# A change to a kernel

A Trainium2 kernel in raw Bass. Each change is traced through the code before it is run; then its result is given, and at the end why.

## The inputs

The reference program's inputs, by name, type and shape:

~~~text
x: float32 [64, 64, 512]
itok_B_0_6: int32 [64]
L0_cond_W: float32 [512, 512]
L0_cond_A: float32 [8, 16, 512]
L0_cond_Bm: float32 [8, 512, 16]
L0_cond_scalings: float32 [8]
L0_ffn_Wsh_up: float32 [2, 512, 256]
L0_ffn_Wsh_down: float32 [2, 256, 512]
L0_ffn_Wrt_up: float32 [16, 512, 256]
L0_ffn_Wrt_down: float32 [16, 256, 512]
L0_ffn_W_router: float32 [512, 16]
~~~

## The kernel

This version passes the check below. Parts that the changes do not touch are left out, as marked.

~~~python
from contextlib import ExitStack
import concourse.bass as bass
from concourse import mybir
F32 = mybir.dt.float32
BF16 = mybir.dt.bfloat16
F16 = mybir.dt.float16
I32 = mybir.dt.int32
U32 = mybir.dt.uint32
ALU = mybir.AluOpType
ACT = mybir.ActivationFunctionType
AX_X = mybir.AxisListType.X
RMAX = bass.bass_isa.ReduceOp.max
P = 128
B, S, H = 64, 64, 512
TOK = B * S
HK = H // P
D = 256
DM = D // P
E_SH, E_RT = 2, 16
K_TOP = 2
N_AD, RANK = 8, 16
AR = N_AD * RANK
assert AR == P
CHUNK = 256
NT = CHUNK // P
NB = CHUNK // S
NC = TOK // CHUNK
TT = TOK // P
EM = E_SH * DM
EARLY = 6
LATE = NC - EARLY
NJ = (TOK * K_TOP + E_RT * (P - 1)) // P
NJ_2 = NJ // 2
NJ_ALL = NJ + 1
assert NJ % 2 == 1
GRP = 8
NG = TT // GRP * K_TOP
WU, WD = HK * D, DM * H
UP_HI, UP_LO, DN_HI, DN_LO = 0, WU, 2 * WU, 2 * WU + WD
WE = 2 * (WU + WD)
SPLITS = 2 * (E_RT + 1)
A_HALF = NC // 2
SCALED = SH_UP, SH_DN, RT_UP, RT_DN, C_EARLY, C_ALL = range(6)
SH_FIRST, SH_REST, ROUTED = range(3)
EXP_ONE = 1 << 23
TOP = 14
BIAS = 127
HEAD = 2 * (TOP + 1) + H.bit_length() - 1 - (TOP + 1)
assert EARLY == NC - EARLY - 4 and EARLY <= A_HALF and NC % 4 == 0 and NC == E_RT and EM == HK and NG == 8
def adaln_moe_kernel(nc, xT, x_rows, idx, WT, AT, BmT, scal, sh_up, sh_dn, rt_w, w_r, out):
    ctx = ExitStack()
    with ctx:
        def sb(name, shape, dt=F32):
            return ctx.enter_context(nc.sbuf_tensor(name, shape, dt))
        def sem(name):
            return ctx.enter_context(nc.semaphore(name))
        def sems(name, n=2):
            return [sem(f"{name}{s}") for s in range(n)]
        xc_dram = nc.dram_tensor("xc_dram", [TOK, H], F32, kind="Internal").ap()
        xcT_dram = nc.dram_tensor("xcT_dram", [NC, P, HK * CHUNK], F32, kind="Internal").ap()
        s_dram = nc.dram_tensor("s_dram", [TOK, H], F32, kind="Internal").ap()
        r_dram = nc.dram_tensor("r_dram", [NJ * P, H], F32, kind="Internal").ap()
        shw = sb("shw", [P, E_SH, WE], F16)
        rtw = sb("rtw", [P, E_RT + 1, WE], F16)
        def arrived(e):
            return rtw[:, bass.ds(e, 1), :].rearrange("p a n -> p (a n)").bitcast(F32)
        spare = rtw[:, E_RT, :].bitcast(F32)
        condT_in = spare[:, 0:HK * CHUNK]
        xres = spare[:, HK * CHUNK:].rearrange("p (t h) -> p t h", t=NT)
        act_in = [sb(f"act_in{s}", [P, HK, CHUNK]) for s in range(2)]
        rows = [sb(f"rows{s}", [P, NT, H]) for s in range(2)]
        hid = [sb(f"hid{s}", [P, HK, CHUNK]) for s in range(2)]
        xam = [sb(f"xam{s}", [P, CHUNK]) for s in range(2)]
        actT = [v[:].rearrange("p k t -> p (k t)").bitcast(F16).rearrange("p (a k t) -> p a k t", a=2, k=HK) for v in act_in]
        hidT = [v[:].rearrange("p k t -> p (k t)").bitcast(F16).rearrange("p (a k t) -> p a k t", a=2, k=EM) for v in hid]
        tmp = sb("tmp", [P, EM * CHUNK])
        mid = [tmp[:, s * D:(s + 1) * D] for s in range(2)]
        midT = [tmp[:, (2 + s) * D:(3 + s) * D].bitcast(F16).rearrange("p (a m t) -> p a m t", a=2, m=DM) for s in range(2)]
        region = sb("region", [P, HK * H + HK * AR + H + HK * E_RT])
        def carve(sizes):
            at, views = 0, []
            for shape, dt in sizes:
# ... lines 83 to 94 left out
                views.append(v)
            assert at <= HK * H + HK * AR + H + HK * E_RT
            return views
        wt, at_, bmt, wr = carve([((HK, H), F32), ((HK, AR), F32), ((H,), F32), ((HK, E_RT), F32)])
        acc0, acc1, pref = carve([((TT, E_RT), F32)] * 3)
        inv_bufs = carve([((GRP, P), F16), ((GRP, NJ_ALL), F16)] * 2)
        in_part, in_val = inv_bufs[0::2], inv_bufs[1::2]
# ... lines 102 to 124 left out
        mask = sb("mask", [P, B])
# ... lines 126 to 130 left out
        zsum = sb("zsum", [P, TT])
        gate = sb("gate", [P, K_TOP, TT])
        chosen = sb("chosen", [P, K_TOP, TT])
        oh = [sb(f"oh{r}", [P, TT, E_RT], BF16) for r in range(K_TOP)]
        oh_sum = sb("oh_sum", [P, TT, E_RT], BF16)
        cnt_i = sb("cnt_i", [P, E_RT], I32)
        tiles_i = sb("tiles_i", [P, E_RT], I32)
        tiles_f = sb("tiles_f", [P, E_RT])
        end_t = [sb(f"end_t{s}", [P, E_RT]) for s in range(2)]
        start_s = sb("start_s", [P, E_RT])
        pos_f = sb("pos_f", [P, K_TOP, TT])
        pos = sb("pos", [P, K_TOP, TT], I32)
        hi_i = sb("hi_i", [P, K_TOP, TT], I32)
        lo_i = sb("lo_i", [P, K_TOP, TT], I32)
        hi_f = sb("hi_f", [P, K_TOP, TT])
        lo_f = sb("lo_f", [P, K_TOP, TT])
        past = sb("past", [P, E_RT])
        tile_col = sb("tile_col", [P, 1])
        tile_e = sb("tile_e", [1, NJ_ALL // 2, 4], I32)
# ... lines 150 to 152 left out
        largest = sb("largest", [P, len(SCALED)])
# ... lines 154 to 156 left out
        scale = sb("scale", [P, len(SCALED)], I32)
        unscale = sb("unscale", [P, len(SCALED)], I32)
        un_up, to_mid, un_dn = sb("un_up", [P, 3]), sb("to_mid", [P, 3]), sb("un_dn", [P, 3])
        def col(v, n):
            return v[:, n:n + 1]
        slot_idx = [sb(f"slot_idx{s}", [P, 1], I32) for s in range(2)]
        row_idx = [sb(f"row_idx{s}", [P, K_TOP, NT], I32) for s in range(4)]
        bank = [ctx.enter_context(nc.psum_tensor(f"bank{i}", [P, 512], F32)) for i in range(8)]
        XA, COND, XPOSE, LOGIT = bank[0], bank[1:3], bank[3:5], bank[5]
        PRE, TOT, INV, TILE_E = bank[6], bank[7], bank[0], bank[5]
        UP, DOWN = bank[1:3], bank[3:5]
        R_XT, R_UP, R_MT, R_DN = [bank[0], bank[5]], bank[6:8], bank[2:0:-1], bank[3:5]
        w_adapters, w_mask, w_cond, w_shared = sem("w_adapters"), sem("w_mask"), sem("w_cond"), sem("w_shared")
        w_loaded = sems("w_loaded", 4)
        lot_max_ready, largest_ready, reduced, scale_ready, un_ready = (
            sem("lot_max_ready"), sem("largest_ready"), sem("reduced"), sem("scale_ready"), sem("un_ready"))
# ... lines 173 to 175 left out
        xgT_half, midT_half = sem("xgT_half"), sem("midT_half")
        iotas, masks, consts = sem("iotas"), sem("masks"), sem("consts")
        v_step = sem("v_step")
        act_loaded, act_used = sems("act_loaded"), sem("act_used")
        xa_ready, xam_ready = sem("xa_ready"), sem("xam_ready")
        cond_ready, rows_ready = sem("cond_ready"), sem("rows_ready")
        xpose_ready, condT_ready = sem("xpose_ready"), sem("condT_ready")
# ... lines 183 to 206 left out
        def flat(ap):
            return ap.rearrange("p k t -> p (k t)")
        def chunk_rows(dram, c):
            return dram[bass.ds(c * CHUNK, CHUNK), :].rearrange("(t p) h -> p t h", p=P)
        def chunk_T(dram, c):
            return dram[bass.ds(c, 1)].rearrange("a p n -> p (a n)")
        def tile_rows(dram, n):
            return dram[bass.ds(n * P, P), :]
        def early_condT(c):
            if c == 0:
                return tmp[:]
            return region[:, HK * H:HK * H + HK * CHUNK] if c % 2 == 0 and c < EARLY else condT_in
# ... lines 219 to 224 left out
        def by_block(v):
            return v.rearrange("p (k t) -> p k t", k=HK)
        @block.sync
        def _(sp):
            sp.dma_start(at_, AT).then_inc(w_adapters, 16)
            sp.dma_start(flat(act_in[0][:]), chunk_T(xT, 0)).then_inc(act_loaded[0], 16)
            sp.dma_start(sc_col[:], scal).then_inc(w_mask, 16)
            sp.dma_start(idx_b[:], idx.partition_broadcast(P)).then_inc(w_mask, 16)
            for dst, src in ((wt, WT), (bmt, BmT), (wr, w_r)):
                sp.dma_start(dst, src).then_inc(w_cond, 16)
            sp.dma_start(flat(act_in[1][:]), chunk_T(xT, 1)).then_inc(act_loaded[1], 16)
            sp.dma_start(arrived(0), sh_up).then_inc(w_shared, 16)
            sp.dma_start(spare, sh_dn).then_inc(w_shared, 16)
            for r in range(4):
                sp.dma_start(arrived(r + 1), rt_w[:, r, :]).then_inc(w_loaded[r], 16)
            def cond_chunk(i, s, more):
                c = 2 * i + s
                if more:
                    sp.wait_ge(act_used, c + 1)
                    sp.dma_start(flat(act_in[s][:]), chunk_T(xT, c + 2)).then_inc(act_loaded[s], 16)
                sp.wait_ge(rows_ready, NT * c + NT)
                sp.dma_start(chunk_rows(xc_dram, c), rows[s][:]).then_inc(rows_stored[s], 16)
                sp.wait_ge(condT_ready, NT * c + NT)
                sp.dma_start(chunk_T(xcT_dram, c), flat(hid[s][:])).then_inc(condT_stored[s], 16)
            def weights_chunk(i, s, last=False):
                cond_chunk(i, s, True)
                for r in (2 * s, 2 * s + 1):
                    n = 4 * i + r
                    if last and r == 3:
                        sp.wait_ge(w_split, 2)
                    sp.wait_ge(lot_max_ready, n + 1)
                    sp.dma_start(arrived(n + 5), rt_w[:, bass.ds(n + 4, 1), :].rearrange("p a n -> p (a n)")).then_inc(w_loaded[r], 16)
            with sp.Fori(0, E_RT // 4 - 2) as i:
                for s in range(2):
                    weights_chunk(i, s)
            for s in range(2):
                weights_chunk(E_RT // 4 - 2, s, last=True)
            with sp.Fori(E_RT // 4 - 1, A_HALF - 1) as i:
                for s in range(2):
                    cond_chunk(i, s, True)
            def load_condT(c, s, place):
                sp.dma_start(place, chunk_T(xcT_dram, c)).then_inc(condT_loaded[s], 16)
            def load_x(c):
                sp.dma_start(xres, chunk_rows(x_rows, c)).then_inc(x_loaded, 16)
            sp.wait_ge(condT_stored[0], 16)
            load_condT(0, 0, early_condT(0))
            cond_chunk(A_HALF - 1, 0, False)
            sp.wait_ge(w_split, SPLITS)
            sp.wait_ge(condT_stored[1], 16)
            load_condT(1, 1, early_condT(1))
            load_x(0)
            cond_chunk(A_HALF - 1, 1, False)
            for s in range(2):
                sp.wait_ge(condT_stored[s], 16 * A_HALF)
            def next_condT(c):
                sp.wait_ge(actT_ready, c + 1 if c + 2 < EARLY else c + 2)
                load_condT(c + 2, c % 2, early_condT(c + 2))
            sp.wait_ge(cond_ready, TT)
# ... lines 283 to 307 left out
            def store_sums(c):
                sp.wait_ge(weighed, c - EARLY + 1)
                sp.wait_ge(shared_ready, NT * c + NT)
                sp.dma_start(chunk_rows(out, c), sum_rows(c)).then_inc(out_stored, 16)
# ... lines 312 to 329 left out
            def store_early(k, n):
                sp.wait_ge(e_weighed, k + n)
                sp.dma_start(out[k * CHUNK:(k + n) * CHUNK, :].rearrange("(t p) h -> p t h", p=P),
                             sum_rows(k, n)).then_inc(e_stored, 16)
            for s in range(2):
                late_loads(A_HALF - 2, s)
            store_early(0, 2)
            for s in range(2):
                store_sums(NC - 5 + s)
            store_early(2, EARLY - 2)
            for c in range(NC - 3, NC - 1):
                store_sums(c)
            sp.wait_ge(weighed, LATE)
            for n in range(TT - NT, TT):
                sp.wait_ge(shared_ready, n + 1)
# ... lines 345 to 348 left out
        def _(pool):
            def iota(dst, n):
                nc.gpsimd.iota(dst, [[1, n]], base=0, channel_multiplier=0,
                               allow_small_or_imprecise_dtypes=True).then_inc(iotas, 1)
# ... lines 353 to 360 left out
            nc.gpsimd.memset(lower[:], 1.0).then_inc(masks, 1)
            pool.wait_ge(masks, 3)
            nc.gpsimd.affine_select(out=ident[:], in_=ident[:], compare_op=ALU.not_equal, fill=1.0, base=0,
                                    pattern=[[-1, P]], channel_multiplier=1).then_inc(consts, 1)
            nc.gpsimd.affine_select(out=lower[:], in_=lower[:], compare_op=ALU.is_gt, fill=0.0, base=0,
                                    pattern=[[1, P]], channel_multiplier=-1).then_inc(consts, 1)
            def reduce_max(n, a, b):
                pool.wait_ge(largest_ready, n)
                nc.gpsimd.partition_all_reduce(largest_all[:, a:b], largest[:, a:b], P, RMAX).then_inc(reduced, 1)
            reduce_max(1, SH_UP, RT_UP)
            reduce_max(2, RT_UP, C_ALL)
            def add_x(i, s):
                c = 2 * i + s
                pool.wait_ge(shared_ready, NT * c + NT)
                pool.wait_ge(x_loaded, 16 * (c + 1))
                nc.gpsimd.tensor_tensor(rows[s][:], rows[s][:], xres, ALU.add).then_inc(sum_ready, 1)
            def low_condT(c):
                pool.wait_ge(condT_half, c + 1)
                nc.gpsimd.tensor_tensor(actT[c % 2][:, 1], by_block(early_condT(c)), actT[c % 2][:, 0],
                                        ALU.subtract).then_inc(actT_ready, 1)
            def low_hid(c):
                pool.wait_ge(hid_half, c + 1)
                nc.gpsimd.tensor_tensor(hidT[c % 2][:, 1], by_block(tmp[:]), hidT[c % 2][:, 0],
                                        ALU.subtract).then_inc(hid_ready, 1)
            low_condT(0)
            low_condT(1)
            for c in range(EARLY - 2):
                low_hid(c)
                if c == 0:
                    reduce_max(3, C_ALL, C_ALL + 1)
                low_condT(c + 2)
                if c:
                    add_x((c - 1) // 2, (c - 1) % 2)
            low_hid(EARLY - 2)
            pool.wait_ge(sorted_ready, 1)
            for s in range(2):
                pool.wait_ge(rows_stored[s], 16 * A_HALF)
            def gather(i, s, first):
                j = 2 * i + s
# ... lines 400 to 459 left out
        def _(act):
            def high(dst, src, n):
                nc.scalar.activation(dst, src, ACT.Copy, scale=col(scale, n).bitcast(F32)).then_inc(w_half, 1)
            def high_routed(e):
                act.wait_ge(w_split, 2 * e + 1)
                high(rtw[:, bass.ds(e, 1), UP_HI:UP_HI + WU].rearrange("p a n -> p (a n)"), arrived(e + 1)[:, 0:WU], RT_UP)
                act.wait_ge(w_split, 2 * e + 2)
                high(rtw[:, bass.ds(e, 1), DN_HI:DN_HI + WD].rearrange("p a n -> p (a n)"), arrived(e + 1)[:, WU:], RT_DN)
            def high_condT(c, s, n=C_ALL, early=False, place=None):
                act.wait_ge(condT_loaded[s], 8 * (c - s) + 16)
                if early and c < 2:
                    act.wait_ge(act_used, NC - 1 + c)
                else:
                    act.wait_ge(up_ready, EM * c - EM)
                src, by = place or (early_condT(c) if early else late_condT(s)), col(scale, n).bitcast(F32)
                last = nc.scalar.activation(actT[s][:, 0], by_block(src), ACT.Copy, scale=by)
                if early:
                    last = nc.scalar.activation(src, src, ACT.Copy, scale=by)
                last.then_inc(condT_half, 1)
            def cond_rows(i, s, first=False):
                c = 2 * i + s
                if not first:
                    act.wait_ge(rows_stored[s], 16 * i)
                    act.wait_ge(c_chunk_ready, c - 1)
                for t in range(NT):
                    act.wait_ge(cond_ready, NT * c + t + 1)
                    nc.scalar.copy(rows[s][:, t, :], COND[t][:]).then_inc(rows_ready, 1)
            for s in range(2):
                cond_rows(0, s, first=True)
            act.wait_ge(scale_ready, 1)
            high(shw[:, :, UP_HI:UP_HI + WU], arrived(0).rearrange("p (e n) -> p e n", e=E_SH), SH_UP)
            high(shw[:, :, DN_HI:DN_HI + WD], spare.rearrange("p (e n) -> p e n", e=E_SH), SH_DN)
            with act.Fori(1, A_HALF // 2) as i:
                for s in range(2):
                    cond_rows(i, s)
            act.wait_ge(scale_ready, 2)
            with act.Fori(A_HALF // 2, A_HALF - 1) as i:
                for s in range(2):
                    for n in range(2):
                        high_routed(4 * i - NC + 2 * s + n)
                    cond_rows(i, s)
            for s in range(2):
                for n in range(2):
                    high_routed(E_RT - 4 + 2 * s + n)
                if s:
                    high_condT(0, 0, C_EARLY, early=True)
                cond_rows(A_HALF - 1, s)
            def gelus(c, s, n=SH_REST, early=False, blocks=range(EM)):
                if early and c == 0:
                    act.wait_ge(actT_ready, 1)
# ... lines 510 to 537 left out
            for c in range(EARLY):
                gelus(c, c % 2, SH_FIRST, early=True, blocks=range(0 if c else 2, EM))
                high_hid(c, c % 2, SH_FIRST, early=True)
                if c + 2 == EARLY:
                    act.wait_ge(scale_ready, 3)
                if c < EARLY - 1:
                    high_condT(c + 2, c % 2, C_EARLY if c + 2 < EARLY else C_ALL, early=True)
                if c == 1:
# ... lines 546 to 598 left out
        def _(dve):
            steps = [0]
            def link(ins):
                steps[0] += 1
                ins.then_inc(v_step, 1)
                dve.wait_ge(v_step, steps[0])
# ... lines 605 to 610 left out
            def mask_xa(c, s):
                dve.wait_ge(xa_ready, c + 1)
                nc.vector.tensor_tensor(
                    xam[s][:].rearrange("p (b t) -> p b t", b=NB), XA[:, 0:CHUNK].rearrange("p (b t) -> p b t", b=NB),
                    mask[:, bass.ds(c * NB, NB)].unsqueeze(2).to_broadcast([P, NB, S]), ALU.mult,
                ).then_inc(xam_ready, 1)
            def cond_T(c, i, s, first=False):
                if not first:
                    dve.wait_ge(condT_stored[s], 16 * i)
                for t in range(NT):
                    dve.wait_ge(xpose_ready, NT * c + t + 1)
                    nc.vector.tensor_copy(hid[s][:, :, t * P:(t + 1) * P],
                                          XPOSE[t][:].rearrange("p (k t) -> p k t", k=HK)).then_inc(condT_ready, 1)
# ... lines 624 to 637 left out
            def row_max(c, s):
                dve.wait_ge(rows_ready, NT * c + NT)
                nc.vector.tensor_reduce(c_chunk[:, bass.ds(c, 1)], rows[s][:].rearrange("p t h -> p (t h)"), AX_X, ALU.max,
                                        apply_absolute_value=True).then_inc(c_chunk_ready, 1)
# ... lines 642 to 648 left out
            def scales(n, a, b):
                dve.wait_ge(reduced, n)
                link(nc.vector.tensor_scalar(expo[:, a:b], largest_all[:, a:b].bitcast(I32), 255 * EXP_ONE, None, ALU.bitwise_and))
                link(nc.vector.tensor_scalar(neg_expo[:, a:b], expo[:, a:b], float(30 * EXP_ONE), -1.0, ALU.max, ALU.mult))
                link(nc.vector.tensor_scalar(unscale[:, a:b], neg_expo[:, a:b], -1.0, float(-TOP * EXP_ONE), ALU.mult, ALU.add))
                nc.vector.tensor_scalar(scale[:, a:b], neg_expo[:, a:b], float((TOP + 2 * BIAS) * EXP_ONE), None,
                                        ALU.add).then_inc(scale_ready, 1)
            def result_scales(n, c, up, dn):
                link(nc.vector.tensor_tensor(col(un_up, n), col(unscale, c).bitcast(F32), col(unscale, up).bitcast(F32), ALU.mult))
                nc.vector.tensor_scalar(col(to_mid, n).bitcast(I32), col(un_up, n).bitcast(I32), -1.0,
                                        float((2 * BIAS - HEAD) * EXP_ONE), ALU.mult, ALU.add)
                nc.vector.scalar_tensor_tensor(col(un_dn, n), col(un_up, n), float(1 << HEAD), col(unscale, dn).bitcast(F32),
                                               ALU.mult, ALU.mult).then_inc(un_ready, 1)
            def low(dst, src, n, hi, half):
                dve.wait_ge(w_half, half)
                nc.vector.scalar_tensor_tensor(dst, src, col(scale, n).bitcast(F32), hi, ALU.mult, ALU.subtract).then_inc(w_split, 1)
            def low_routed(e):
                def part(at):
                    return rtw[:, bass.ds(e, 1), at:at + WU].rearrange("p a n -> p (a n)")
                low(part(UP_LO), arrived(e + 1)[:, 0:WU], RT_UP, part(UP_HI), 2 * e + 3)
                low(part(DN_LO), arrived(e + 1)[:, WU:], RT_DN, part(DN_HI), 2 * e + 4)
            def end_chunk(c, i, s, first=False):
                cond_T(c, i, s, first)
                top(c, s)
            def search_step(i, s, lots, first=False):
                mask_xa(2 * i + s, s)
                row_max(2 * i + s - 1, 1 - s)
                for at in lots:
                    lot_maxima(*at)
                end_chunk(2 * i + s - 1, i - 1 + s, 1 - s, first)
            mask_xa(0, 0)
            dve.wait_ge(w_shared, 2 * 16)
            nc.vector.tensor_reduce(col(largest, SH_UP), arrived(0), AX_X, ALU.max, apply_absolute_value=True)
            nc.vector.tensor_reduce(col(largest, SH_DN), spare, AX_X, ALU.max,
                                    apply_absolute_value=True).then_inc(largest_ready, 1)
            search_step(0, 1, [(0, (0, 1))], first=True)
            scales(1, SH_UP, RT_UP)
            search_step(1, 0, [(0, (2, 3)), (1, (0,))], first=True)
            search_step(1, 1, [(1, (1, 2, 3))])
            low(shw[:, :, UP_LO:UP_LO + WU], arrived(0).rearrange("p (e n) -> p e n", e=E_SH), SH_UP, shw[:, :, UP_HI:UP_HI + WU], 1)
# ... lines 689 to 693 left out
            dve.wait_ge(lot_max_ready, E_RT)
            nc.vector.tensor_reduce(largest[:, RT_UP:RT_DN + 1], lot_max[:], AX_X, ALU.max)
            nc.vector.tensor_reduce(col(largest, C_EARLY), c_chunk[:, 0:EARLY], AX_X, ALU.max).then_inc(largest_ready, 1)
            scales(2, RT_UP, C_ALL)
            result_scales(SH_FIRST, C_EARLY, SH_UP, SH_DN)
            with dve.Fori(A_HALF // 2, A_HALF) as i:
                for s in range(2):
                    c = 2 * i + s
                    mask_xa(c, s)
                    row_max(c - 1, 1 - s)
                    for n in range(2):
                        low_routed(2 * c - NC + n)
                    end_chunk(c - 1, i - 1 + s, 1 - s)
            cond_T(NC - 1, A_HALF - 1, 1)
            top(NC - 1, 1)
            dve.wait_ge(top_ready, NC)
            for r in range(K_TOP):
                link(nc.vector.tensor_tensor(oh[r][:], iota_e[:].unsqueeze(1).to_broadcast([P, TT, E_RT]),
                                             chosen[:, r, :].unsqueeze(2).to_broadcast([P, TT, E_RT]), ALU.is_equal))
            nc.vector.tensor_tensor(oh_sum[:], oh[0][:], oh[1][:], ALU.add).then_inc(onehot_ready, 1)
            row_max(NC - 1, 1)
            dve.wait_ge(c_chunk_ready, NC)
# ... lines 716 to 747 left out
            link(nc.vector.tensor_scalar(lo_i[:], pos[:], P - 1, None, ALU.bitwise_and))
            link(nc.vector.tensor_copy(hi_f[:], hi_i[:]))
            link(nc.vector.tensor_copy(lo_f[:], lo_i[:]))
            scales(3, C_ALL, C_ALL + 1)
            result_scales(SH_REST, C_ALL, SH_UP, SH_DN)
            result_scales(ROUTED, C_ALL, RT_UP, RT_DN)
            def places(i, first=False):
# ... lines 755 to 854 left out
        @block.tensor
        def _(pe):
            mm = nc.tensor.matmul
            def cond_products(c, i, s, first=False):
                pe.wait_ge(act_loaded[s], 16 * (i + 1))
                if not first:
                    pe.wait_ge(xam_ready, c)
                for k in range(HK):
                    last = mm(XA[:, 0:CHUNK], at_[:, k, :], act_in[s][:, k, :], start=(k == 0), stop=(k == HK - 1))
                last.then_inc(xa_ready, 1)
                if first:
                    pe.wait_ge(w_cond, 3 * 16)
                for t in range(NT):
                    if not first:
                        pe.wait_ge(rows_ready, NT * c - NT + t + 1)
                    for k in range(HK):
                        last = mm(COND[t][:], act_in[s][:, k, t * P:(t + 1) * P], wt[:, k, :], start=(k == 0), stop=False)
                last.then_inc(act_used, 1)
            def adapter_products(c, s):
                pe.wait_ge(xam_ready, c + 1)
                for t in range(NT):
                    mm(COND[t][:], xam[s][:, t * P:(t + 1) * P], bmt, start=False, stop=True).then_inc(cond_ready, 1)
            def cond_transposes(c, s, first=False):
                for t in range(NT):
                    pe.wait_ge(rows_ready, NT * c + t + 1)
                    if not first:
                        pe.wait_ge(condT_ready, NT * c - NT + t + 1)
                    for k in range(HK):
                        last = nc.tensor.transpose(XPOSE[t][:, k * P:(k + 1) * P], rows[s][:, t, k * P:(k + 1) * P], ident[:])
                    last.then_inc(xpose_ready, 1)
            def router_products(c, s, first=False):
                pe.wait_ge(condT_ready, NT * c + NT)
                if not first:
                    pe.wait_ge(logit_copied, c)
                for t in range(NT):
                    for k in range(HK):
                        last = mm(LOGIT[:, t * E_RT:(t + 1) * E_RT], hid[s][:, k, t * P:(t + 1) * P], wr[:, k, :],
                                  start=(k == 0), stop=(k == HK - 1))
                last.then_inc(logit_ready, 1)
            def cond_step(c, i, s, first=False):
                cond_products(c, i, s)
                cond_transposes(c - 1, 1 - s, first)
                adapter_products(c, s)
                router_products(c - 1, 1 - s, first)
            pe.wait_ge(w_adapters, 16)
            pe.wait_ge(consts, 2)
            cond_products(0, 0, 0, first=True)
            adapter_products(0, 0)
            cond_step(1, 0, 1, first=True)
            with pe.Fori(1, A_HALF) as i:
                cond_step(2 * i, i, 0)
                cond_step(2 * i + 1, i, 1)
            cond_transposes(NC - 1, 1)
            PASSES = ((0, 0), (0, 1), (1, 0))
            def prefix_products():
                pe.wait_ge(onehot_ready, 1)
                mm(PRE[:], lower[:], oh_sum[:].rearrange("p t e -> p (t e)"), start=True, stop=True)
                mm(TOT[:], ones[:], oh_sum[:].rearrange("p t e -> p (t e)"), start=True, stop=True).then_inc(prefix_ready, 1)
            def tile_expert_product():
                pe.wait_ge(tile_col_ready, 1)
                mm(TILE_E[0:1, 0:NJ_ALL + 2], tile_col[:], ident[:, 0:NJ_ALL + 2], start=True, stop=True).then_inc(tile_row_ready, 1)
            def inversion_products(g):
                pe.wait_ge(place_ready, g + 1)
# ... lines 918 to 921 left out
            def shared_up(i, s, first=False, blocks=range(EM)):
                c = 2 * i + s
                pe.wait_ge(actT_ready, c + 1)
                for em in blocks:
                    e, m = em // DM, em % DM
                    if not (first and em < 2):
                        pe.wait_ge(gelu_ready, EM * c + em - 1)
                    for k in range(HK):
                        for n, (wp, xp) in enumerate(PASSES):
                            w0 = (UP_HI, UP_LO)[wp] + k * D + m * P
                            last = mm(UP[em % 2][:, 0:CHUNK], shw[:, e, w0:w0 + P], actT[s][:, xp, k, :],
                                      start=(k == 0 and n == 0), stop=(k == HK - 1 and n == 2))
                    last.then_inc(up_ready, 1)
# ... lines 935 to 946 left out
            pe.wait_ge(w_split, 2)
            pe.wait_ge(rows_ready, TT)
            shared_up(0, 0, first=True)
            shared_up(0, 1, blocks=range(2))
            router_products(NC - 1, 1)
            shared_up(0, 1, blocks=range(2, EM))
            prefix_products()
            shared_down(0, 0, first=True)
            shared_up(1, 0)
# ... lines 956 to 1047 left out
def kernel(x, itok_B_0_6, L0_cond_W, L0_cond_A, L0_cond_Bm, L0_cond_scalings, L0_ffn_Wsh_up, L0_ffn_Wsh_down,
# ... lines 1049 to 1052 left out
    def blocks(w, e, k, n):
        return np.ascontiguousarray(np.asarray(w).reshape(e, k, P, n).transpose(2, 0, 1, 3))
# ... lines 1055 to 1072 left out
    args = [nc.dram_tensor(name, v.shape, mybir.dt.from_np(v.dtype), kind="ExternalInput").ap()
            for name, v in arrays.items()]
    out = nc.dram_tensor("out", [TOK, H], F32, kind="ExternalOutput").ap()
# ... lines 1076 to 1079 left out
~~~

## The check

Each version is built for the chip and then run in the instruction-level simulator with its race detector on. The run must end, and the outputs must be finite and agree with the reference within bounds. A version can fail by a data race, a semaphore race, a deadlock, NaN or inf, wrong values, a read of memory that it has not written, or a refusal by the build. The simulator fills memory that was never written with NaN and refuses most reads of bytes that still belong to an earlier tile.

## Change 1, to the kernel above

~~~diff
--- before.py
+++ after.py
@@ -40,7 +40,7 @@
 WE = 2 * (WU + WD)
 SPLITS = 2 * (E_RT + 1)
 A_HALF = NC // 2
-SCALED = SH_UP, SH_DN, RT_UP, RT_DN, C_EARLY, C_ALL = range(6)
+SCALED = LIN_W, LIN_A, SH_UP, SH_DN, RT_UP, RT_DN, C_EARLY, C_ALL = range(8)
 SH_FIRST, SH_REST, ROUTED = range(3)
 EXP_ONE = 1 << 23
 TOP = 14
@@ -64,6 +64,9 @@
         rtw = sb("rtw", [P, E_RT + 1, WE], F16)
         def arrived(e):
             return rtw[:, bass.ds(e, 1), :].rearrange("p a n -> p (a n)").bitcast(F32)
+        w_place, a_place = 13, 14
+        w_in = arrived(w_place).rearrange("p (k h) -> p k h", k=HK)
+        at_in = arrived(a_place)[:, 0:HK * AR].rearrange("p (k r) -> p k r", k=HK)
         spare = rtw[:, E_RT, :].bitcast(F32)
         condT_in = spare[:, 0:HK * CHUNK]
         xres = spare[:, HK * CHUNK:].rearrange("p (t h) -> p t h", t=NT)
@@ -73,8 +76,10 @@
         xam = [sb(f"xam{s}", [P, CHUNK]) for s in range(2)]
         actT = [v[:].rearrange("p k t -> p (k t)").bitcast(F16).rearrange("p (a k t) -> p a k t", a=2, k=HK) for v in act_in]
         hidT = [v[:].rearrange("p k t -> p (k t)").bitcast(F16).rearrange("p (a k t) -> p a k t", a=2, k=EM) for v in hid]
+        arena = sb("arena", [P, HK * CHUNK])
         tmp = sb("tmp", [P, EM * CHUNK])
         mid = [tmp[:, s * D:(s + 1) * D] for s in range(2)]
+        xp = [v[:].bitcast(F16).rearrange("p (a k t) -> p a k t", a=2, k=HK) for v in (tmp, arena)]
         midT = [tmp[:, (2 + s) * D:(3 + s) * D].bitcast(F16).rearrange("p (a m t) -> p a m t", a=2, m=DM) for s in range(2)]
         region = sb("region", [P, HK * H + HK * AR + H + HK * E_RT])
         def carve(sizes):
@@ -95,7 +100,7 @@
                 views.append(v)
             assert at <= HK * H + HK * AR + H + HK * E_RT
             return views
-        wt, at_, bmt, wr = carve([((HK, H), F32), ((HK, AR), F32), ((H,), F32), ((HK, E_RT), F32)])
+        wt, at_, bmt, wr = carve([((2, HK, H), F16), ((2, HK, AR), F16), ((H,), F32), ((HK, E_RT), F32)])
         acc0, acc1, pref = carve([((TT, E_RT), F32)] * 3)
         inv_bufs = carve([((GRP, P), F16), ((GRP, NJ_ALL), F16)] * 2)
         in_part, in_val = inv_bufs[0::2], inv_bufs[1::2]
@@ -131,8 +136,12 @@
         zsum = sb("zsum", [P, TT])
         gate = sb("gate", [P, K_TOP, TT])
         chosen = sb("chosen", [P, K_TOP, TT])
-        oh = [sb(f"oh{r}", [P, TT, E_RT], BF16) for r in range(K_TOP)]
-        oh_sum = sb("oh_sum", [P, TT, E_RT], BF16)
+        words = TT * E_RT // 2
+        oh = [arena[:, r * words:(r + 1) * words].bitcast(BF16).rearrange("p (t e) -> p t e", t=TT) for r in range(K_TOP + 1)]
+        oh_sum = oh.pop()
+        at = (K_TOP + 1) * words
+        hi_i, lo_i, hi_f, lo_f = [arena[:, at + n * K_TOP * TT:at + (n + 1) * K_TOP * TT].bitcast(I32 if n < 2 else F32)
+                                  .rearrange("p (r t) -> p r t", r=K_TOP) for n in range(4)]
         cnt_i = sb("cnt_i", [P, E_RT], I32)
         tiles_i = sb("tiles_i", [P, E_RT], I32)
         tiles_f = sb("tiles_f", [P, E_RT])
@@ -140,10 +149,6 @@
         start_s = sb("start_s", [P, E_RT])
         pos_f = sb("pos_f", [P, K_TOP, TT])
         pos = sb("pos", [P, K_TOP, TT], I32)
-        hi_i = sb("hi_i", [P, K_TOP, TT], I32)
-        lo_i = sb("lo_i", [P, K_TOP, TT], I32)
-        hi_f = sb("hi_f", [P, K_TOP, TT])
-        lo_f = sb("lo_f", [P, K_TOP, TT])
         past = sb("past", [P, E_RT])
         tile_col = sb("tile_col", [P, 1])
         tile_e = sb("tile_e", [1, NJ_ALL // 2, 4], I32)
@@ -157,6 +162,13 @@
         scale = sb("scale", [P, len(SCALED)], I32)
         unscale = sb("unscale", [P, len(SCALED)], I32)
         un_up, to_mid, un_dn = sb("un_up", [P, 3]), sb("to_mid", [P, 3]), sb("un_dn", [P, 3])
+        x_max = [sb(f"x_max{s}", [P, 1]) for s in range(2)]
+        x_max_all = [sb(f"x_max_all{s}", [P, 1]) for s in range(2)]
+        x_expo = [sb(f"x_expo{s}", [P, 1], I32) for s in range(2)]
+        x_unscale = [sb(f"x_unscale{s}", [P, 1], I32) for s in range(2)]
+        x_scale = [sb(f"x_scale{s}", [P, 1], I32) for s in range(2)]
+        un_cond = [sb(f"un_cond{s}", [P, 1]) for s in range(2)]
+        w_to_a = sb("w_to_a", [P, 1])
         def col(v, n):
             return v[:, n:n + 1]
         slot_idx = [sb(f"slot_idx{s}", [P, 1], I32) for s in range(2)]
@@ -176,6 +188,10 @@
         xgT_half, midT_half = sem("xgT_half"), sem("midT_half")
         iotas, masks, consts = sem("iotas"), sem("masks"), sem("consts")
         v_step = sem("v_step")
+        lin_half, lin_split = sem("lin_half"), sem("lin_split")
+        x_max_found, x_max_ready, x_reduced = sem("x_max_found"), sem("x_max_ready"), sem("x_reduced")
+        x_expo_ready, x_scale_ready = sem("x_expo_ready"), sem("x_scale_ready")
+        x_half, x_split = sem("x_half"), sem("x_split")
         act_loaded, act_used = sems("act_loaded"), sem("act_used")
         xa_ready, xam_ready = sem("xa_ready"), sem("xam_ready")
         cond_ready, rows_ready = sem("cond_ready"), sem("rows_ready")
@@ -226,54 +242,63 @@
             return v.rearrange("p (k t) -> p k t", k=HK)
         @block.sync
         def _(sp):
-            sp.dma_start(at_, AT).then_inc(w_adapters, 16)
+            sp.dma_start(at_in, AT).then_inc(w_adapters, 16)
             sp.dma_start(flat(act_in[0][:]), chunk_T(xT, 0)).then_inc(act_loaded[0], 16)
             sp.dma_start(sc_col[:], scal).then_inc(w_mask, 16)
             sp.dma_start(idx_b[:], idx.partition_broadcast(P)).then_inc(w_mask, 16)
-            for dst, src in ((wt, WT), (bmt, BmT), (wr, w_r)):
+            for dst, src in ((w_in, WT), (bmt, BmT), (wr, w_r)):
                 sp.dma_start(dst, src).then_inc(w_cond, 16)
             sp.dma_start(flat(act_in[1][:]), chunk_T(xT, 1)).then_inc(act_loaded[1], 16)
             sp.dma_start(arrived(0), sh_up).then_inc(w_shared, 16)
             sp.dma_start(spare, sh_dn).then_inc(w_shared, 16)
+            sp.wait_ge(act_used, 1)
+            sp.dma_start(flat(act_in[0][:]), chunk_T(xT, 2)).then_inc(act_loaded[0], 16)
             for r in range(4):
                 sp.dma_start(arrived(r + 1), rt_w[:, r, :]).then_inc(w_loaded[r], 16)
-            def cond_chunk(i, s, more):
+            def cond_chunk(i, s, more=True, first=False):
                 c = 2 * i + s
                 if more:
-                    sp.wait_ge(act_used, c + 1)
-                    sp.dma_start(flat(act_in[s][:]), chunk_T(xT, c + 2)).then_inc(act_loaded[s], 16)
+                    if first:
+                        sp.wait_ge(act_used, 2)
+                    else:
+                        sp.wait_ge(x_split, c)
+                    sp.dma_start(flat(act_in[1 - s][:]), chunk_T(xT, c + 3)).then_inc(act_loaded[1 - s], 16)
                 sp.wait_ge(rows_ready, NT * c + NT)
                 sp.dma_start(chunk_rows(xc_dram, c), rows[s][:]).then_inc(rows_stored[s], 16)
                 sp.wait_ge(condT_ready, NT * c + NT)
                 sp.dma_start(chunk_T(xcT_dram, c), flat(hid[s][:])).then_inc(condT_stored[s], 16)
-            def weights_chunk(i, s, last=False):
-                cond_chunk(i, s, True)
+            def weights_chunk(i, s):
+                cond_chunk(i, s, first=(i == 0 and s == 0))
                 for r in (2 * s, 2 * s + 1):
                     n = 4 * i + r
-                    if last and r == 3:
+                    if n + 5 == w_place:
+                        sp.wait_ge(act_used, 2)
+                        sp.wait_ge(lin_split, 2)
+                    if n + 5 == E_RT:
                         sp.wait_ge(w_split, 2)
                     sp.wait_ge(lot_max_ready, n + 1)
                     sp.dma_start(arrived(n + 5), rt_w[:, bass.ds(n + 4, 1), :].rearrange("p a n -> p (a n)")).then_inc(w_loaded[r], 16)
-            with sp.Fori(0, E_RT // 4 - 2) as i:
+            for i in range(E_RT // 4 - 1):
                 for s in range(2):
                     weights_chunk(i, s)
-            for s in range(2):
-                weights_chunk(E_RT // 4 - 2, s, last=True)
-            with sp.Fori(E_RT // 4 - 1, A_HALF - 1) as i:
-                for s in range(2):
-                    cond_chunk(i, s, True)
+            with sp.Fori(E_RT // 4 - 1, A_HALF - 2) as i:
+                for s in range(2):
+                    cond_chunk(i, s)
+            cond_chunk(A_HALF - 2, 0)
+            cond_chunk(A_HALF - 2, 1, more=False)
             def load_condT(c, s, place):
                 sp.dma_start(place, chunk_T(xcT_dram, c)).then_inc(condT_loaded[s], 16)
             def load_x(c):
                 sp.dma_start(xres, chunk_rows(x_rows, c)).then_inc(x_loaded, 16)
             sp.wait_ge(condT_stored[0], 16)
+            sp.wait_ge(act_used, NC - 1)
             load_condT(0, 0, early_condT(0))
-            cond_chunk(A_HALF - 1, 0, False)
+            cond_chunk(A_HALF - 1, 0, more=False)
             sp.wait_ge(w_split, SPLITS)
             sp.wait_ge(condT_stored[1], 16)
             load_condT(1, 1, early_condT(1))
             load_x(0)
-            cond_chunk(A_HALF - 1, 1, False)
+            cond_chunk(A_HALF - 1, 1, more=False)
             for s in range(2):
                 sp.wait_ge(condT_stored[s], 16 * A_HALF)
             def next_condT(c):
@@ -336,9 +361,9 @@
             store_early(0, 2)
             for s in range(2):
                 store_sums(NC - 5 + s)
+            store_sums(NC - 3)
             store_early(2, EARLY - 2)
-            for c in range(NC - 3, NC - 1):
-                store_sums(c)
+            store_sums(NC - 2)
             sp.wait_ge(weighed, LATE)
             for n in range(TT - NT, TT):
                 sp.wait_ge(shared_ready, n + 1)
@@ -367,8 +392,32 @@
             def reduce_max(n, a, b):
                 pool.wait_ge(largest_ready, n)
                 nc.gpsimd.partition_all_reduce(largest_all[:, a:b], largest[:, a:b], P, RMAX).then_inc(reduced, 1)
-            reduce_max(1, SH_UP, RT_UP)
-            reduce_max(2, RT_UP, C_ALL)
+            def x_reduce(c, s):
+                pool.wait_ge(x_max_ready, c - 1)
+                pool.wait_ge(scale_ready, 1)
+                nc.gpsimd.partition_all_reduce(x_max_all[s][:], x_max[s][:], P, RMAX).then_inc(x_reduced, 1)
+            def x_low(c, s):
+                pool.wait_ge(x_half, c - 1)
+                nc.gpsimd.tensor_tensor(un_cond[s][:], x_unscale[s][:].bitcast(F32), col(unscale, LIN_W).bitcast(F32), ALU.mult)
+                nc.gpsimd.tensor_tensor(xp[s][:, 1], act_in[s][:], xp[s][:, 0], ALU.subtract).then_inc(x_split, 1)
+            def x_split_step(c, s):
+                x_low(c, s)
+                x_reduce(c + 2, s)
+            reduce_max(1, LIN_W, SH_UP)
+            reduce_max(2, SH_UP, RT_UP)
+            for s in range(2):
+                x_reduce(2 + s, s)
+            with pool.Fori(1, A_HALF // 2) as i:
+                for s in range(2):
+                    x_split_step(2 * i + s, s)
+            x_split_step(NC // 2, 0)
+            reduce_max(3, RT_UP, C_ALL)
+            x_split_step(NC // 2 + 1, 1)
+            with pool.Fori(A_HALF // 2 + 1, A_HALF - 1) as i:
+                for s in range(2):
+                    x_split_step(2 * i + s, s)
+            for s in range(2):
+                x_low(NC - 2 + s, s)
             def add_x(i, s):
                 c = 2 * i + s
                 pool.wait_ge(shared_ready, NT * c + NT)
@@ -387,7 +436,7 @@
             for c in range(EARLY - 2):
                 low_hid(c)
                 if c == 0:
-                    reduce_max(3, C_ALL, C_ALL + 1)
+                    reduce_max(4, C_ALL, C_ALL + 1)
                 low_condT(c + 2)
                 if c:
                     add_x((c - 1) // 2, (c - 1) % 2)
@@ -476,6 +525,14 @@
                 if early:
                     last = nc.scalar.activation(src, src, ACT.Copy, scale=by)
                 last.then_inc(condT_half, 1)
+            def high_linear(dst, src, n):
+                nc.scalar.activation(dst, src, ACT.Copy, scale=col(scale, n).bitcast(F32)).then_inc(lin_half, 1)
+            def high_x(c, s):
+                act.wait_ge(x_scale_ready, c - 1)
+                act.wait_ge(act_used, c - 1)
+                by = x_scale[s][:].bitcast(F32)
+                nc.scalar.activation(xp[s][:, 0], act_in[s][:], ACT.Copy, scale=by)
+                nc.scalar.activation(act_in[s][:], act_in[s][:], ACT.Copy, scale=by).then_inc(x_half, 1)
             def cond_rows(i, s, first=False):
                 c = 2 * i + s
                 if not first:
@@ -483,21 +540,31 @@
                     act.wait_ge(c_chunk_ready, c - 1)
                 for t in range(NT):
                     act.wait_ge(cond_ready, NT * c + t + 1)
-                    nc.scalar.copy(rows[s][:, t, :], COND[t][:]).then_inc(rows_ready, 1)
+                    if first:
+                        ins = nc.scalar.copy(rows[s][:, t, :], COND[t][:])
+                    else:
+                        ins = nc.scalar.activation(rows[s][:, t, :], COND[t][:], ACT.Copy, scale=un_cond[s][:])
+                    ins.then_inc(rows_ready, 1)
+            act.wait_ge(scale_ready, 1)
+            high_linear(wt[:, 0], w_in, LIN_W)
+            high_linear(at_[:, 0], at_in, LIN_A)
             for s in range(2):
                 cond_rows(0, s, first=True)
-            act.wait_ge(scale_ready, 1)
+                high_x(2 + s, s)
+            act.wait_ge(scale_ready, 2)
             high(shw[:, :, UP_HI:UP_HI + WU], arrived(0).rearrange("p (e n) -> p e n", e=E_SH), SH_UP)
             high(shw[:, :, DN_HI:DN_HI + WD], spare.rearrange("p (e n) -> p e n", e=E_SH), SH_DN)
             with act.Fori(1, A_HALF // 2) as i:
                 for s in range(2):
                     cond_rows(i, s)
-            act.wait_ge(scale_ready, 2)
+                    high_x(2 * i + s + 2, s)
+            act.wait_ge(scale_ready, 3)
             with act.Fori(A_HALF // 2, A_HALF - 1) as i:
                 for s in range(2):
                     for n in range(2):
                         high_routed(4 * i - NC + 2 * s + n)
                     cond_rows(i, s)
+                    high_x(2 * i + s + 2, s)
             for s in range(2):
                 for n in range(2):
                     high_routed(E_RT - 4 + 2 * s + n)
@@ -539,7 +606,7 @@
                 gelus(c, c % 2, SH_FIRST, early=True, blocks=range(0 if c else 2, EM))
                 high_hid(c, c % 2, SH_FIRST, early=True)
                 if c + 2 == EARLY:
-                    act.wait_ge(scale_ready, 3)
+                    act.wait_ge(scale_ready, 4)
                 if c < EARLY - 1:
                     high_condT(c + 2, c % 2, C_EARLY if c + 2 < EARLY else C_ALL, early=True)
                 if c == 1:
@@ -670,19 +737,53 @@
             def end_chunk(c, i, s, first=False):
                 cond_T(c, i, s, first)
                 top(c, s)
-            def search_step(i, s, lots, first=False):
-                mask_xa(2 * i + s, s)
+            def x_largest(i, s):
+                dve.wait_ge(act_loaded[s], 16 * (i + 1))
+                nc.vector.tensor_reduce(x_max[s][:], flat(act_in[s][:]), AX_X, ALU.max, apply_absolute_value=True).then_inc(x_max_found, 1)
+                dve.wait_ge(x_max_found, 2 * i + s - 1)
+                nc.vector.tensor_scalar(x_max[s][:].bitcast(I32), x_max[s][:].bitcast(I32), 255 * EXP_ONE, None,
+                                        ALU.bitwise_and).then_inc(x_max_ready, 1)
+            def x_scales(c, s):
+                dve.wait_ge(x_reduced, c - 1)
+                nc.vector.tensor_scalar(x_expo[s][:], x_max_all[s][:].bitcast(I32), float(30 * EXP_ONE), None,
+                                        ALU.max).then_inc(x_expo_ready, 1)
+                dve.wait_ge(x_expo_ready, c - 1)
+                nc.vector.tensor_scalar(x_unscale[s][:], x_expo[s][:], float(-TOP * EXP_ONE), None, ALU.add)
+                nc.vector.tensor_scalar(x_scale[s][:], x_expo[s][:], -1.0, float((TOP + 2 * BIAS) * EXP_ONE),
+                                        ALU.mult, ALU.add).then_inc(x_scale_ready, 1)
+            def search_step(i, s, lots, first=False, masked=False):
+                if not masked:
+                    mask_xa(2 * i + s, s)
                 row_max(2 * i + s - 1, 1 - s)
                 for at in lots:
                     lot_maxima(*at)
+                x_largest(i + 1, s)
                 end_chunk(2 * i + s - 1, i - 1 + s, 1 - s, first)
+                x_scales(2 * i + s + 2, s)
+            def low_linear(dst, src, n, hi, half):
+                dve.wait_ge(lin_half, half)
+                nc.vector.scalar_tensor_tensor(dst, src, col(scale, n).bitcast(F32), hi, ALU.mult, ALU.subtract).then_inc(lin_split, 1)
             mask_xa(0, 0)
+            dve.wait_ge(w_cond, 3 * 16)
+            dve.wait_ge(w_adapters, 16)
+            nc.vector.tensor_reduce(col(largest, LIN_W), arrived(w_place), AX_X, ALU.max, apply_absolute_value=True)
+            nc.vector.tensor_reduce(col(largest, LIN_A), arrived(a_place)[:, 0:HK * AR], AX_X, ALU.max,
+                                    apply_absolute_value=True).then_inc(largest_ready, 1)
+            scales(1, LIN_W, SH_UP)
             dve.wait_ge(w_shared, 2 * 16)
             nc.vector.tensor_reduce(col(largest, SH_UP), arrived(0), AX_X, ALU.max, apply_absolute_value=True)
             nc.vector.tensor_reduce(col(largest, SH_DN), spare, AX_X, ALU.max,
                                     apply_absolute_value=True).then_inc(largest_ready, 1)
-            search_step(0, 1, [(0, (0, 1))], first=True)
-            scales(1, SH_UP, RT_UP)
+            mask_xa(1, 1)
+            low_linear(wt[:, 1], w_in, LIN_W, wt[:, 0], 1)
+            low_linear(at_[:, 1], at_in, LIN_A, at_[:, 0], 2)
+            dve.wait_ge(scale_ready, 1)
+            link(nc.vector.tensor_tensor(w_to_a[:], col(scale, LIN_W).bitcast(F32), col(unscale, LIN_A).bitcast(F32), ALU.mult))
+            link(nc.vector.tensor_scalar(mask[:], mask[:], w_to_a[:], None, ALU.mult))
+            x_largest(1, 0)
+            x_scales(2, 0)
+            search_step(0, 1, [(0, (0, 1))], first=True, masked=True)
+            scales(2, SH_UP, RT_UP)
             search_step(1, 0, [(0, (2, 3)), (1, (0,))], first=True)
             search_step(1, 1, [(1, (1, 2, 3))])
             low(shw[:, :, UP_LO:UP_LO + WU], arrived(0).rearrange("p (e n) -> p e n", e=E_SH), SH_UP, shw[:, :, UP_HI:UP_HI + WU], 1)
@@ -694,16 +795,24 @@
             dve.wait_ge(lot_max_ready, E_RT)
             nc.vector.tensor_reduce(largest[:, RT_UP:RT_DN + 1], lot_max[:], AX_X, ALU.max)
             nc.vector.tensor_reduce(col(largest, C_EARLY), c_chunk[:, 0:EARLY], AX_X, ALU.max).then_inc(largest_ready, 1)
-            scales(2, RT_UP, C_ALL)
+            scales(3, RT_UP, C_ALL)
             result_scales(SH_FIRST, C_EARLY, SH_UP, SH_DN)
-            with dve.Fori(A_HALF // 2, A_HALF) as i:
-                for s in range(2):
-                    c = 2 * i + s
-                    mask_xa(c, s)
-                    row_max(c - 1, 1 - s)
-                    for n in range(2):
-                        low_routed(2 * c - NC + n)
-                    end_chunk(c - 1, i - 1 + s, 1 - s)
+            def low_step(i, s, more=True):
+                c = 2 * i + s
+                mask_xa(c, s)
+                row_max(c - 1, 1 - s)
+                for n in range(2):
+                    low_routed(2 * c - NC + n)
+                if more:
+                    x_largest(i + 1, s)
+                end_chunk(c - 1, i - 1 + s, 1 - s)
+                if more:
+                    x_scales(c + 2, s)
+            with dve.Fori(A_HALF // 2, A_HALF - 1) as i:
+                for s in range(2):
+                    low_step(i, s)
+            for s in range(2):
+                low_step(A_HALF - 1, s, more=False)
             cond_T(NC - 1, A_HALF - 1, 1)
             top(NC - 1, 1)
             dve.wait_ge(top_ready, NC)
@@ -748,7 +857,7 @@
             link(nc.vector.tensor_scalar(lo_i[:], pos[:], P - 1, None, ALU.bitwise_and))
             link(nc.vector.tensor_copy(hi_f[:], hi_i[:]))
             link(nc.vector.tensor_copy(lo_f[:], lo_i[:]))
-            scales(3, C_ALL, C_ALL + 1)
+            scales(4, C_ALL, C_ALL + 1)
             result_scales(SH_REST, C_ALL, SH_UP, SH_DN)
             result_scales(ROUTED, C_ALL, RT_UP, RT_DN)
             def places(i, first=False):
@@ -855,12 +964,19 @@
         @block.tensor
         def _(pe):
             mm = nc.tensor.matmul
-            def cond_products(c, i, s, first=False):
-                pe.wait_ge(act_loaded[s], 16 * (i + 1))
+            PASSES = ((0, 0), (0, 1), (1, 0))
+            def cond_products(c, i, s, first=False, whole=False):
+                if whole:
+                    pe.wait_ge(act_loaded[s], 16 * (i + 1))
+                else:
+                    pe.wait_ge(x_split, c - 1)
                 if not first:
                     pe.wait_ge(xam_ready, c)
                 for k in range(HK):
-                    last = mm(XA[:, 0:CHUNK], at_[:, k, :], act_in[s][:, k, :], start=(k == 0), stop=(k == HK - 1))
+                    for n, (ap, bp) in enumerate(PASSES[0:1] if whole else PASSES):
+                        last = mm(XA[:, 0:CHUNK], at_in[:, k, :] if whole else at_[:, ap, k, :],
+                                  act_in[s][:, k, :] if whole else xp[s][:, bp, k, :],
+                                  start=(k == 0 and n == 0), stop=(k == HK - 1 and (whole or n == 2)))
                 last.then_inc(xa_ready, 1)
                 if first:
                     pe.wait_ge(w_cond, 3 * 16)
@@ -868,7 +984,10 @@
                     if not first:
                         pe.wait_ge(rows_ready, NT * c - NT + t + 1)
                     for k in range(HK):
-                        last = mm(COND[t][:], act_in[s][:, k, t * P:(t + 1) * P], wt[:, k, :], start=(k == 0), stop=False)
+                        for n, (ap, bp) in enumerate(PASSES[0:1] if whole else PASSES):
+                            at = slice(t * P, (t + 1) * P)
+                            last = mm(COND[t][:], act_in[s][:, k, at] if whole else xp[s][:, ap, k, at],
+                                      w_in[:, k, :] if whole else wt[:, bp, k, :], start=(k == 0 and n == 0), stop=False)
                 last.then_inc(act_used, 1)
             def adapter_products(c, s):
                 pe.wait_ge(xam_ready, c + 1)
@@ -892,20 +1011,20 @@
                                   start=(k == 0), stop=(k == HK - 1))
                 last.then_inc(logit_ready, 1)
             def cond_step(c, i, s, first=False):
-                cond_products(c, i, s)
+                cond_products(c, i, s, whole=first)
                 cond_transposes(c - 1, 1 - s, first)
                 adapter_products(c, s)
                 router_products(c - 1, 1 - s, first)
             pe.wait_ge(w_adapters, 16)
             pe.wait_ge(consts, 2)
-            cond_products(0, 0, 0, first=True)
+            cond_products(0, 0, 0, first=True, whole=True)
             adapter_products(0, 0)
             cond_step(1, 0, 1, first=True)
+            pe.wait_ge(lin_split, 2)
             with pe.Fori(1, A_HALF) as i:
                 cond_step(2 * i, i, 0)
                 cond_step(2 * i + 1, i, 1)
             cond_transposes(NC - 1, 1)
-            PASSES = ((0, 0), (0, 1), (1, 0))
             def prefix_products():
                 pe.wait_ge(onehot_ready, 1)
                 mm(PRE[:], lower[:], oh_sum[:].rearrange("p t e -> p (t e)"), start=True, stop=True)
@@ -947,9 +1066,8 @@
             pe.wait_ge(w_split, 2)
             pe.wait_ge(rows_ready, TT)
             shared_up(0, 0, first=True)
-            shared_up(0, 1, blocks=range(2))
             router_products(NC - 1, 1)
-            shared_up(0, 1, blocks=range(2, EM))
+            shared_up(0, 1)
             prefix_products()
             shared_down(0, 0, first=True)
             shared_up(1, 0)
~~~

### Trace

1. Hunks in order.
 - `SCALED` gains LIN_W and LIN_A (8 columns).
 - `w_in` and `at_in` live in rtw slots 13 and 14. `arena` is added, and `xp` views tmp and arena as fp16 halves.
 - `wt` and `at_` become fp16 pairs. `oh`, `oh_sum`, `hi_i`, `lo_i`, `hi_f`, `lo_f` move into arena.
 - Small x_* tiles, `un_cond`, `w_to_a` and nine semaphores are added.
 - SP loads chunk c+3 in `cond_chunk(c)`, unrolls the weights loop and reorders the late stores.
 - Pool gains `x_reduce`, `x_low` and `x_split_step`, and reduce_max is renumbered 1 to 4.
 - ACT gains `high_linear` and `high_x`, and rows are scaled by `un_cond`.
 - DVE gains `x_largest`, `x_scales`, `low_linear` and `low_step`, and scales are renumbered.
 - PE uses three passes from chunk 2 on, and the second shared_up is no longer split.

2. Sizes. NC=16, A_HALF=8, HK=4, CHUNK=256. WE=4096 fp16, so a slot is 2048 fp32; `w_in` needs 4·512=2048 and `at_in` needs 512. tmp is 1024 fp32, or 2·4·256 fp16, which fits `xp[0]`. In arena, three one-hot views take 3·256=768 words and four index views take 4·64=256, so 1024 in all, an exact fit. Carve is partly left out, so its three-dimensional case cannot be checked; the bytes of `wt` and `at_` are unchanged.

3. Are slots 13 and 14 overwritten while `w_in` is in use? The load with n+5==13 is n=8 and waits `act_used` 2 (PE finished the whole products of chunks 0 and 1) and `lin_split` 2 (both low halves done, each after its high half). Slot 14 is n=9, later on the same queue. Closed by those waits.

4. x loads. Chunks 0, 1 and 2 are loaded up front. `cond_chunk(0)` loads 3 after `act_used` 2. `cond_chunk(c)` waits `x_split` c, which is x_low(c+1) because x_low(2) gives 1, then loads c+3 into the buffer of chunk c+1. c=12 loads 15 and c=13 loads none. Each chunk arrives once, and per-parity counts match 16·(i+1).

5. Scaling. COND must carry sW·sx. XA carries sA·sx, and `mask` is multiplied by `w_to_a` = sW/sA after mask_xa(1,1), so chunks 0 and 1 use the plain mask and whole fp32 inputs. Rows are multiplied by `un_cond` = 1/(sx·sW). The arithmetic agrees. Both updates go through `link`, so the next mask read follows the write.

6. Reuse of `un_cond[s]`. x_low(c+2) overwrites it after `x_half` c+1, signalled by ACT's high_x(c+2), which sits behind cond_rows(c) on ACT. The Trainium skill (PSUM page) calls the ScalarE queue strict FIFO. Likewise `x_unscale[s]` is rewritten only after `x_reduced`, which Pool issues behind x_low of the earlier chunk. Nothing overlaps.

7. Reuse of xp. high_x(c) waits `act_used` c-1, so PE has finished chunk c-2 in the same buffer. tmp is loaded with condT only after `act_used` 15, the end of chunk 14. The arena one-hots come after `cond_T(NC-1)`, which waits `xpose_ready`, and PE raises that behind the products of chunk 15. Closed.

8. First trips for progress. DVE runs x_largest(1,0), giving `x_max_ready` 1. Pool passes reduce_max(1), reduce_max(2) and x_reduce(2), giving `x_reduced` 1. x_scales(2,0) gives `x_scale_ready` 1, ACT gives `x_half` 1 and Pool gives `x_split` 1. search_step(0,1) then supplies `x_max_ready` 2 for x_reduce(3). These trips run.

9. Middle trip c=5. Pool's x_low(5) needs high_x(5), whose scale came from DVE step 3. x_reduce(7) then needs `x_max_ready` 6, raised by x_largest(3,1) in DVE step 5. That x_largest needs chunk 7, loaded by cond_chunk(4) after `x_split` 4, which is x_low(5). DVE does not need Pool's next item before raising it. The trip runs. Lines 689 to 693 of DVE are left out; the printed steps before and after place chunks 4 to 7 there.

10. Can Pool reach the third reduction? Its Fori(1, 4) covers c=2..7, ending with x_low(7) and x_reduce(9), which waits `x_max_ready` 8. DVE has raised one from x_largest(1,0) and seven from steps 1 to 7 (chunks 3..9), so 8. It passes.

11. Pool's next line is `x_split_step(NC // 2, 0)`: x_low(8), then x_reduce(10,0), which waits `pool.wait_ge(x_max_ready, c - 1)` = 9. Only after it stands `reduce_max(3, RT_UP, C_ALL)`. The ninth increment is the largest of chunk 10, by x_largest(5,0), inside `low_step(4, 0)`, the first trip of `dve.Fori(A_HALF // 2, A_HALF - 1)`.

12. What does DVE do before that trip? It raises `largest_ready` 3 and then calls `scales(3, RT_UP, C_ALL)`, whose first line is `dve.wait_ge(reduced, 3)`. `reduced` is incremented only in `reduce_max`, and stands at 2; x_reduce increments `x_reduced` instead. So DVE waits for Pool's third reduce_max, while Pool waits for a DVE instruction behind that very wait.

13. Could the omitted DVE lines supply the ninth? They precede scales(3). A search_step for chunk 8 there would run mask_xa(8) and its `xam_ready` increment twice, since low_step(4,0) runs them for c=8. The printed structure therefore leaves eight.

14. Both waits are unconditional and their queues in order, so no timing escapes the cycle. ACT then stalls at `scale_ready` 3, and SP and PE follow for want of chunk 8's rows. The reordered late stores and the merged shared_up lie beyond this point; their hidden partners cannot be judged.

15. Ranking: no earlier race or wrong read appeared in the early trips. The certain fault is the Pool/DVE cycle at chunk 8: x_reduce(10) against scales(3). The forecast is that the run stops there, on every schedule.

Verdict before the run: it deadlocks (chance of passing: 3 in 100).

### Result

The version deadlocked.

~~~text
DeadlockException: Deadlock detected!
simulate(): machine quiescent with 20 timeline(s) still parked — deadlock:
  Core 0: PL waits for DVE, DVE waits for PL.
  The program has branches, so an instruction said to be still to come may never run.
  Core 0: PL is stuck at I-530 (EventSemaphore, just before kernel.py:398): x_max_ready (Sem131) is 8 and must be >= 9. DVE I-2153 (TensorScalarPtr, kernel.
~~~

## Trying a fix

Steps 10 to 12 found this fault. PL's wait, `x_max_ready` at 8 against 9, is `x_reduce(10, 0)` inside `x_split_step(NC // 2, 0)`. DVE's line is cut; `scales(3, RT_UP, C_ALL)` fits. A repair must put `reduce_max(3, RT_UP, C_ALL)` ahead of that step in Pool's order.

~~~diff
--- before.py
+++ after.py
@@ -411,6 +411,6 @@
                 for s in range(2):
                     x_split_step(2 * i + s, s)
+            reduce_max(3, RT_UP, C_ALL)
             x_split_step(NC // 2, 0)
-            reduce_max(3, RT_UP, C_ALL)
             x_split_step(NC // 2 + 1, 1)
             with pool.Fori(A_HALF // 2 + 1, A_HALF - 1) as i:
~~~

`largest_ready` 3 needs DVE's steps through chunk 7, whose last `x_scales(9, 1)` needs only `x_reduce(9, 1)`, already issued by Pool's loop. `reduced` then reaches 3, DVE enters `low_step` for chunk 8 and supplies the ninth `x_max_ready`. No count changes. The later steps balance through chunk 15. The remaining risk is a hidden fault past chunk 8: the reordered late stores and the merged `shared_up`, whose partners are left out. Chance of passing: 80 in 100.

The patched version passed the check.

The run confirms that, with DVE's order as it stands, Pool's third reduction must precede `x_reduce(10, 0)`; it was not run on a chip. The patch cures the fault. The try's sentence that a repair must put `reduce_max(3, RT_UP, C_ALL)` ahead of the whole step is too strict: only `x_reduce(10, 0)` needs the ninth `x_max_ready`. The patch gives up `x_low(8, 0)` running ahead of the third reduction; placing `reduce_max(3, RT_UP, C_ALL)` between that step's two calls would keep it. The forecast's "DVE's steps through chunk 7" rests partly on left-out lines. The late stores and merged `shared_up` were not tested alone.

## Why change 1 failed

The deciding rule comes from the code: a wait is met only by increments that its producer can still reach. Before the change Pool's in-order queue held no per-chunk reduction between its one-off ones, so no wait ahead of a `reduce_max` needed an increment that DVE makes only after waiting for that same `reduce_max`. The Trainium skill's page on debugging hangs names an unsatisfiable set of semaphore waits as a cause, so a chip would hang too (not run).

The trace in hindsight. The forecast was right. Steps 11 and 12 decided it, on step 10's count, and the patched version's pass bears them out.

Step 8 is false in its order: "Pool gives `x_split` 1. search_step(0,1) then supplies `x_max_ready` 2". Pool issues `x_reduce(3, 1)` before `x_low(2, 0)`, so `x_max_ready` 2 must come before `x_split` 1. Those trips still run.

Step 14 is false in "SP and PE follow ... for want of chunk 8's rows". PE stops in `adapter_products` for chunk 8 at `xam_ready` 9, which stands at 8. SP stops in `cond_chunk` for chunk 7 at `condT_ready` 16, which stands at 14.

Steps 9 and 13 touched omitted DVE lines. The reported count settles that these supply no ninth increment. Step 14 left the late stores and the merged `shared_up` open; the patched version contains both and passed, as it did with the carve that step 2 could not check.

To carry over. When a prefetch chain is added to a queue that also serves one-off reductions, count at each one-off the increments its consumer can have made before blocking on it. A prefetch wait placed ahead of the one-off must not need a later one.
